# A change to a kernel

A Trainium2 kernel in raw Bass. Each change is traced through the code before it is run; then its result is given, and at the end why.

## The inputs

The reference program's inputs, by name, type and shape:

~~~text
x: float32 [128, 128, 128]
adj: float32 [128, 128, 128]
nodemask: float32 [128, 128]
L0_gnn_W1: float32 [5, 128, 256]
L0_gnn_b1: float32 [5, 256]
L0_gnn_W2: float32 [5, 256, 128]
L0_gnn_b2: float32 [5, 128]
L0_gnn_fusion_w: float32 [5]
L1_gnn_Wq: float32 [128, 128]
L1_gnn_Wk: float32 [128, 128]
L1_gnn_Wv: float32 [128, 128]
L1_gnn_Wo: float32 [128, 128]
L1_gnn_bo: float32 [128]
L2_gnn_W: float32 [128, 128]
L2_gnn_b: float32 [128]
L3_gnn_weight: float32 [5, 128, 128]
L3_gnn_w_ih: float32 [384, 128]
L3_gnn_w_hh: float32 [384, 128]
L3_gnn_b_ih: float32 [384]
L3_gnn_b_hh: float32 [384]
~~~

## The kernel

This version passes the check below. Parts that the changes do not touch are left out, as marked.

~~~python
from contextlib import ExitStack
import concourse.bass as bass
from concourse import mybir
F32 = mybir.dt.float32
F32R = mybir.dt.float32r
ALU = mybir.AluOpType
ACT = mybir.ActivationFunctionType
AX_X = mybir.AxisListType.X
P = 128
GB = 4
NG = 2
W = GB * P
HEADS, DH = 8, 16
NN, NS = 25, 32
GROUPS = [list(range(25)), [0, 1, 2, 3, 4, 5, 6, 7, 8], [0, 9, 10, 11, 12, 13, 14],
          [6, 7, 8, 12, 13, 14], [3, 4, 5, 9, 10, 11]]
NK = len(GROUPS)
PAIR = GB * NG
SLOT = [sum(len(nodes) for nodes in GROUPS[1:c]) for c in range(NK + 1)]
NM = SLOT[NK]
NC = NN + NM
RUNS = [[(0, 1, NN, NN, 0)], [(0, 1, 9, 9, 0)], [(0, 1, 1, 1, 9), (9, 1, 6, 6, 10)], [(6, 2, 6, 3, 16)], [(3, 2, 6, 3, 22)]]
LAYERS = 5
LN_EPS, ADJ_EPS = 1e-5, 1e-6
SCALE = float(DH) ** -0.5
BANKS = 4
PAIRS = GB // 2
PER = dict(
# ... lines 29 to 37 left out
PER_GRU = dict(
    a_bin=1, nm3=1, x3=1, x3t_mm=1, h_first=1, h_mm=LAYERS - 1, h_tok=LAYERS - 1,
# ... lines 40 to 43 left out
LAG = 3
MERGE = dict(
# ... lines 46 to 54 left out
def attention_steps(half):
    at = (1, half)
    out = [(*at, "te", 0), (*at, "x1_t", 0), (*at, "qkv", 0)]
    for w in range(PAIRS):
        out += [(*at, "s", w)]
        for kind, j in (("max", 0), ("max", 1), ("t", 0), ("max", 2), ("t", 1), ("p", 0), ("max", 3), ("t", 2), ("p", 1),
                        ("t", 3), ("p", 2), ("p", 3)):
            out += [(*at, kind, BANKS * w + j)]
        out += [(*at, "a", w)]
    return out + [(*at, "u", 0), (*at, "u", 1), (*at, "n", 0), (*at, "n", 1), (*at, "on", 0), (*at, "wo", 0)]
def first_third_steps(half):
    end, last, pair = (1 - half, 1 - half), (2 - half, 1 - half), (0, 0)
    second = [(*last, "x2_t", 0), (*last, "l2_t", 0), (*last, "l2_agg", 0), (*end, "adj_t", 0), (*end, "l0_add", 0)]
    if half == 0:
        return [(*pair, "l0_deg", 0), (*last, "x2", 0), *second, (*pair, "l0_dinv", 0), (*pair, "l0_mask", 0), (*pair, "l0_row", 0),
                (*pair, "l0_turn", 0), (*pair, "l0_col", 0), (*pair, "l0_nat", 0), (*end, "x1", 0),
                (*pair, "l0_nat2", 0), (*pair, "l0_y", 0), (*pair, "l0_hid", 0), (*pair, "l0_hid", 1)]
    return [(*pair, "l0_z", 0), (*pair, "l0_zt", 0), (*pair, "l0_out", 0), (*last, "x2", 0), (*pair, "l0_fuse", 0),
            *second, (*end, "x1", 0)]
def gated_steps(half):
# ... lines 75 to 77 left out
    for n, (lag, g, layer) in enumerate(slots):
        def step(kind):
            return lag, g, kind, layer
        if n == 0:
# ... lines 82 to 90 left out
        else:
            out += [step("in"), (*other, "end", 0), (*new, "bin", 0), (*new, "x3", 0), step("z"),
                    (*new, "begin", 0), (*other, "out", 0), step("he"), step("h_new")]
    return out
def body_steps(merge):
    out = []
    for half in range(NG):
        threads = dict(A=iter(attention_steps(half)), B=iter(first_third_steps(half)), R=iter(gated_steps(half)))
        out += [(thread, *next(threads[thread])) for thread in merge[half]]
        assert all(next(left, None) is None for left in threads.values())
    return out
BODY = {engine: body_steps(merge) for engine, merge in MERGE.items()}
SLOTS = [(g, k) for thread, _, g, kind, k in BODY["tensor"] if kind == "agg"]
BEFORE = {slot: SLOTS[n - 1] for n, slot in enumerate(SLOTS)}
LAG_OF = {(g, k): lag for thread, lag, g, kind, k in BODY["tensor"] if kind == "agg"}
def gnn_stack_kernel(nc, x, adj, nodemask, W1, b1, W2, b2, fusion_w, Wq, Wk, Wv, Wo, bo, L2W, L2b,
                     Wl, w_ih, w_hh, b_ih, b_hh, out):
    NB = x.shape[0]
    ITERS = NB // (GB * NG)
    with ExitStack() as ctx:
        def sb(name, shape, dt=F32):
            return ctx.enter_context(nc.sbuf_tensor(name, shape, dt))
        def sem(name):
            return ctx.enter_context(nc.semaphore(name))
        S = {name: sem(name) for name in PER}
        SG = {name: [sem(f"{name}_g{g}") for g in range(NG)] for name in PER_GRU}
# ... lines 117 to 124 left out
        adjr_in = [sem(f"adjr_in{g}") for g in range(NG)]
        out_done = [sem(f"out_done{g}") for g in range(NG)]
        def wait(eng, name, it, k):
            eng.wait_ge(S[name], it * PER[name] + k)
        def wait_g(eng, name, g, it, k):
            eng.wait_ge(SG[name][g], it * PER_GRU[name] + k)
        def wait_before(eng, name, it, g):
            if it + g > 0:
                wait(eng, name, it + g - 1, PER[name] // NG * (NG - g))
        def program(eng, engine, steps, begun=(), first=None):
            for kind in begun:
                assert (0, kind) in [(lag, kind) for _, lag, g, kind, k in BODY[engine]]
            for it in range(ITERS + LAG):
                for thread, lag, g, kind, k in BODY[engine]:
                    if 0 <= it - lag < ITERS and not (it == 0 and kind in begun) and (it, it - lag, g, kind) != first:
                        steps(it - lag, g, kind, k)
        ident = sb("ident", [P, P])
        ident_small = sb("ident_small", [P, NS])
        member = sb("member", [P, NK, NS])
        member_p = sb("member_p", [P, NK])
        member_x = sb("member_x", [P, NK, NS])
        block_p = sb("block_p", [P, GB])
        head_p = sb("head_p", [P, HEADS])
        slot_p = sb("slot_p", [P, 2])
        sel = sb("sel", [P, GB, NS])
        grp = sb("grp", [P, NK])
        same = sb("same", [P, NM])
        half_neg = sb("half_neg", [P, NG, NK])
        stage = sb("stage", [P, 18, P])
        wT = sb("wT", [P, 18, P])
        WQ, WK, WV, WO, WL2, WHH, WIH, WL, MASK, BIAS = 0, 1, 2, 3, 4, 5, 8, 11, 16, 17
        comp_hi = sb("comp_hi", [P, LAYERS, 3 * P], F32R)
        comp_lo = sb("comp_lo", [P, LAYERS, 3 * P], F32R)
        whh_hi = sb("whh_hi", [P, 3, P], F32R)
        whh_lo = sb("whh_lo", [P, 3, P], F32R)
# ... lines 160 to 205 left out
        y2 = [sb(f"y2_{g}", [P, GB, P]) for g in range(NG)]
# ... lines 207 to 228 left out
        a_r = sb("a_r", [P, GB, P])
        x3 = [sb(f"x3_{g}", [P, GB, P]) for g in range(NG)]
        a_bin = [sb(f"a_bin_{g}", [P, GB, P]) for g in range(NG)]
        hT = [sb(f"hT_{g}", [P, W]) for g in range(NG)]
        h_tok = [sb(f"h_tok_{g}", [P, GB, P]) for g in range(NG)]
        h_hi = [sb(f"h_hi_{g}", [P, W], F32R) for g in range(NG)]
        h_lo = [sb(f"h_lo_{g}", [P, W], F32R) for g in range(NG)]
        agg_hi = [sb(f"agg_hi_{g}", [P, W], F32R) for g in range(NG)]
        agg_lo = [sb(f"agg_lo_{g}", [P, W], F32R) for g in range(NG)]
        tr = [sb(f"tr_{g}", [P, W]) for g in range(NG)]
        tz = [sb(f"tz_{g}", [P, W]) for g in range(NG)]
        un = [sb(f"un_{g}", [P, W]) for g in range(NG)]
        nn = [sb(f"nn_{g}", [P, W]) for g in range(NG)]
        hd = [sb(f"hd_{g}", [P, W]) for g in range(NG)]
        y4 = [sb(f"y4_{g}", [P, GB, P]) for g in range(NG)]
        x4 = [sb(f"x4_{g}", [P, GB, P]) for g in range(NG)]
        stats4 = [sb(f"stats4_{g}", [P, GB, 6]) for g in range(NG)]
        mv4 = [sb(f"mv4_{g}", [P, GB, 2]) for g in range(NG)]
        ve4 = [sb(f"ve4_{g}", [P, GB]) for g in range(NG)]
        rs4 = [sb(f"rs4_{g}", [P, GB]) for g in range(NG)]
        nm3 = [sb(f"nm3_{g}", [P, GB]) for g in range(NG)]
        nm4 = [sb(f"nm4_{g}", [P, GB]) for g in range(NG)]
        def bank(name):
            return ctx.enter_context(nc.psum_tensor(name, [P, 512], F32))
        Q = [bank(f"Q{j}") for j in range(BANKS)]
        M2, RT, RA, RB = (bank(n) for n in ("M2", "RT", "RA", "RB"))
        LAST = (ITERS - 1, NG - 1)
        def parts(it, g, k):
            if (it, g) == LAST and k >= LAYERS - 2:
                n = k - (LAYERS - 2)
                return [(slice(0, W // 2), (RT, RA, RB), n), (slice(W // 2, W), (Q[1], Q[2], Q[3]), n + 1)]
            return [(slice(0, W), (RT, RA, RB), 0)]
        def graphs(c):
            return range(c.start // P, c.stop // P)
        def cols(t):
            return t[:, :, :].rearrange("p b d -> p (b d)")
        def group_cols(t, c):
            if c == 0:
                return t[:, 0:PAIR * NN].rearrange("p (b n) -> p b n", b=PAIR)
            return t[:, PAIR * NN:PAIR * NC].rearrange("p (b n) -> p b n", b=PAIR)[:, :, SLOT[c]:SLOT[c + 1]]
        def group_slots(c):
            return slice(0, NN) if c == 0 else slice(NN + SLOT[c], NN + SLOT[c + 1])
        def per_graph(v):
            return v.unsqueeze(2).broadcast_to([P, GB, P])
        xr = x.rearrange("b n d -> n b d")
        ar = adj.rearrange("b n m -> n b m")
        outr = out.rearrange("b n d -> n b d")
        SQUARE_DMAS = 5
        WEIGHT_DMAS = 1 + 1 + 1 + 1 + 2
        BIAS_DMAS = 4
        FIRST_DMAS = 3
        def load_packed_x(eng, g, it):
            b0 = it * (NG * GB) + g * GB
            for b in range(GB):
                eng.dma_start(xs[g][NS * b:NS * b + NS, :], x[b0 + b, 0:NS, :]).then_inc(xs_in, 16)
        def load_packed_adj(eng, g, it):
            b0 = it * (NG * GB) + g * GB
            for b in range(GB):
                eng.dma_start(adjc[NS * b:NS * b + NS, g, :], adj[b0 + b, 0:NS, 0:NS]).then_inc(small_in, 16)
        block = ctx.enter_context(nc.Block())
        @block.sync
        def _(sp):
# ... lines 291 to 298 left out
            for h in range(2):
                sp.dma_start(W2s[:, :, h, :], W2[:, h * P:(h + 1) * P, :].rearrange("g e d -> e g d")).then_inc(first_in, 16)
            for i, w in enumerate((Wq, Wk, Wv, Wo, L2W)):
                sp.dma_start(stage[:, i, :], w).then_inc(w_first, 16)
            sp.dma_start(stage[:, WHH:WHH + 3, :], w_hh.rearrange("(c p) d -> p c d", p=P)).then_inc(w_in, 16)
            sp.dma_start(stage[:, WIH:WIH + 3, :], w_ih.rearrange("(c p) d -> p c d", p=P)).then_inc(w_in, 16)
            sp.dma_start(stage[:, WL:WL + LAYERS, :], Wl.rearrange("l c d -> c l d")).then_inc(w_in, 16)
            sp.dma_start(stage[:, MASK, :], nodemask).then_inc(w_in, 16)
            sp.dma_start(bo_row[:, :], bo.partition_broadcast(P)).then_inc(w_in, 16)
            sp.dma_start(l2b_row[:, :], L2b.partition_broadcast(P)).then_inc(w_in, 16)
            def load_small(g, it):
                if it == 0:
                    return
                wait(sp, "y_mm", it - 1, 1)
                load_packed_adj(sp, g, it)
                load_packed_x(sp, g, it)
            def load(g, it):
                b0 = it * (NG * GB) + g * GB
                if g:
                    wait(sp, "adj_t", it, g)
                    wait(sp, "deg", it, g)
                elif it > 0:
                    wait(sp, "adj_t", it - 1, NG)
                    wait(sp, "deg", it - 1, NG)
                sp.dma_start(adjn[g][:, :, :], ar[:, b0:b0 + GB, :]).then_inc(adj_in[g], 16)
                if it > 0:
                    wait(sp, "x1", it - 1, g + 1)
                sp.dma_start(xin[g][:, :, :], xr[:, b0:b0 + GB, :]).then_inc(x_in[g], 16)
            def load_again(g, it):
                b0 = it * (NG * GB) + g * GB
                if it > 0:
                    wait_g(sp, "a_bin", g, it - 1, 1)
                sp.dma_start(adjr[g][:, :, :], ar[:, b0:b0 + GB, :]).then_inc(adjr_in[g], 16)
            def store(g, it):
                b0 = it * (NG * GB) + g * GB
                wait_g(sp, "x4", g, it, 2 if (it, g) == LAST else 1)
                sp.dma_start(outr[:, b0:b0 + GB, :], x4[g][:, :, :]).then_inc(out_done[g], 16)
            ORDER = [(0, 0, "small"), (0, 1, "small"), (3, 0, "store"), (2, 1, "again"), (0, 0, "load"),
# ... lines 337 to 352 left out
            for g in range(NG):
                sp.wait_ge(out_done[g], 16 * (ITERS + 1))
        @block.gpsimd
        def _(pool):
            n = [0]
            def after(ins):
                n[0] += 1
                ins.then_inc(w_pool, 1)
                pool.wait_ge(w_pool, n[0])
# ... lines 362 to 386 left out
            def above(m, v):
                return pool.tensor_scalar(v[:, :], m[:, :, 1], 1.0, LN_EPS, ALU.mult, ALU.add)
            def root(v, r):
                return pool.tensor_tensor(r[:, :], v[:, :], half_neg[:, 0, 0:GB], ALU.pow)
            def steps(it, g, kind, k):
                if kind == "l0_deg":
                    wait(pool, "l0_deg", it, 3)
                    pool.tensor_scalar(cols(deg0_z), cols(deg0), 0.0, None, ALU.is_equal).then_inc(S["l0_safe"], 1)
                    wait(pool, "l0_safe", it, 1)
                    pool.tensor_tensor(cols(deg0_s), cols(deg0), cols(deg0_z), ALU.add).then_inc(S["l0_safe"], 1)
                    wait(pool, "l0_safe", it, 2)
                    pool.tensor_tensor(cols(pow0), cols(deg0_s), cols(half_neg), ALU.pow).then_inc(S["l0_pow"], 1)
                elif kind == "l0_add":
                    wait(pool, "ln1", it, 2 * GB * (g + 1))
                    above(mv[g][0], ve[g][0]).then_inc(S["ln1_eps"], 1)
                    wait(pool, "ln1_eps", it, g + 1)
                    root(ve[g][0], rs[g][0]).then_inc(S["ln1_pow"], 1)
                elif kind == "adj_t":
                    wait(pool, "deg", it, g + 1)
                    pool.tensor_scalar(deg_z[g][:, :], deg[g][:, :], 0.0, None, ALU.is_equal).then_inc(S["deg_safe"], 1)
                    wait(pool, "deg_safe", it, 2 * g + 1)
                    pool.tensor_tensor(deg_s[g][:, :], deg[g][:, :], deg_z[g][:, :], ALU.add).then_inc(S["deg_safe"], 1)
                    wait(pool, "deg_safe", it, 2 * g + 2)
                    root(deg_s[g], deg_p[g]).then_inc(S["deg_pow"], 1)
                elif kind == "te":
                    wait(pool, "adj_t", it, g + 1)
                    pool.tensor_scalar(cols(adjTe[g]), cols(adjT[g]), 1.0, ADJ_EPS, ALU.mult, ALU.add).then_inc(S["adj_te"], 1)
                elif kind == "x1_t":
                    wait(pool, "x1", it, g + 1)
                    wait_before(pool, "y2", it, g)
                    pool.tensor_tensor(x1b[g][:, :, :], x1[g][:, :, :], bo_row[:, :].unsqueeze(1).broadcast_to([P, GB, P]), ALU.add)\
                        .then_inc(S["x1_b"], 1)
                elif kind == "wo":
                    wait(pool, "ln2", it, 2 * GB * (g + 1))
                    above(mv[g][1], ve[g][1]).then_inc(S["ln2_eps"], 1)
                    wait(pool, "ln2_eps", it, g + 1)
                    root(ve[g][1], rs[g][1]).then_inc(S["ln2_pow"], 1)
                elif kind == "l2_t":
                    wait(pool, "t_b", it, g + 1)
                    wait(pool, "dinv", it, g + 1)
                    pool.tensor_tensor(t_d[:, :, :], t_b[:, :, :], per_graph(dinv[g][:, :]), ALU.mult).then_inc(S["t_d"], 1)
                elif kind == "l2_agg":
                    wait(pool, "ln3", it, 2 * GB * (g + 1))
                    above(mv[g][2], ve[g][2]).then_inc(S["ln3_eps"], 1)
                    wait(pool, "ln3_eps", it, g + 1)
                    root(ve[g][2], rs[g][2]).then_inc(S["ln3_pow"], 1)
                elif kind == "begin" or (kind == "turn" and k):
                    for c, _, d in parts(it, g, k):
                        wait_g(pool, "h_hi", g, it, k + 1 + d)
                        pool.tensor_tensor(h_lo[g][:, c], hT[g][:, c], h_hi[g][:, c], ALU.subtract).then_inc(SG["h_lo"][g], 1)
                elif kind == "z":
                    for c, _, d in parts(it, g, k):
                        wait_g(pool, "n_act", g, it, k + 1 + d)
                        pool.tensor_tensor(hd[g][:, c], hT[g][:, c], nn[g][:, c], ALU.subtract).then_inc(SG["hd"][g], 1)
                elif kind == "end":
                    wait_g(pool, "ln4", g, it, 2 * GB)
                    above(mv4[g], ve4[g]).then_inc(SG["ln4_eps"][g], 1)
                    wait_g(pool, "ln4_eps", g, it, 1)
                    root(ve4[g], rs4[g]).then_inc(SG["ln4_pow"][g], 1)
            program(pool, "gpsimd", steps)
        @block.scalar
        def _(act):
            def normalise(o, y, r, n, graphs=GB):
                for b in range(graphs):
                    ins = act.activation(o[:, b, :], y[:, b, :], ACT.Identity, bias=n[:, b:b + 1], scale=r[:, b:b + 1])
                return ins
            load_packed_adj(act, 1, 0)
            for g in range(NG):
# ... lines 455 to 457 left out
            def steps(it, g, kind, k):
                n = GB * g + k
                if kind == "l0_y":
                    wait(act, "y_mm", it, 1)
                    act.activation(cols(y_t), M2[:, 0:PAIR * NC], ACT.Copy).then_inc(S["y_t"], 1)
                elif kind == "l0_hid":
                    if it == 0:
                        act.wait_ge(w_evac, 1)
                    wait(act, "w1_mm", it, k + 1)
                    for c in range(NK):
                        ins = act.activation(group_cols(hid_t[:, k, :], c), group_cols(RB if it + k == 0 else M2, c), ACT.Relu,
                                             bias=b1c[:, c, k:k + 1])
                    ins.then_inc(S["hid_t"], 1)
                elif kind == "l0_z":
                    if it == 0:
                        act.wait_ge(zeros_ready, 1)
                    wait(act, "z_mm", it, 1)
                    act.activation(z_t[:, 0, :, 0:NN], M2[:, 0:PAIR * NN].rearrange("p (b n) -> p b n", b=PAIR), ACT.Copy)
                    act.activation(z_t[:, 1, :, 0:NM], M2[:, PAIR * NN:PAIR * NC].rearrange("p (b n) -> p b n", b=PAIR), ACT.Copy)\
                        .then_inc(S["z_t"], 1)
                elif kind == "l0_zt":
                    wait(act, "zt_mm", it, 1)
                    act.activation(z_s[:, :, :, :].rearrange("p c g d -> p (c g d)"), M2[:, :], ACT.Copy).then_inc(S["z_s"], 1)
                elif kind == "l0_out":
                    if it == 0:
                        act.wait_ge(w_fuse, 1)
                    wait(act, "o_mm", it, 1)
                    for c in range(NK):
                        to = f_t[:, 0:PAIR, 0:NN] if c == 0 else o_r[:, :, SLOT[c]:SLOT[c + 1]]
                        ins = act.activation(to, group_cols(M2, c), ACT.Relu, bias=fusion_b2[:, c:c + 1], scale=fusion[:, c:c + 1])
                    ins.then_inc(S["o_relu"], 1)
                elif kind == "adj_t":
                    wait(act, "adjt_mm", it, g + 1)
                    act.activation(cols(adjT[g]), (RT if it + g == 0 else M2)[:, :], ACT.Copy).then_inc(S["adj_t"], 1)
                elif kind == "x1_t":
                    wait(act, "x1t_mm", it, g + 1)
                    act.activation(cols(xT[g]), Q[1][:, :], ACT.Copy).then_inc(S["x1_t"], 1)
                elif kind == "qkv":
                    wait(act, "k_mm", it, g + 1)
                    for i in range(2):
                        act.activation(km[g][:, :, i, :], Q[0][:, :].rearrange("p (b k) -> p b k", b=GB), ACT.Copy,
                                       scale=slot_p[:, i:i + 1]).then_inc(S["k_t"], 1)
                    wait(act, "q_mm", it, g + 1)
                    act.activation(cols(qT[g]), Q[2][:, :], ACT.Copy).then_inc(S["q_t"], 1)
                elif kind == "max":
                    wait(act, "s_neg", it, BANKS * PAIRS * g + k + 1)
# ... lines 504 to 507 left out
                elif kind == "a":
                    wait(act, "av_mm", it, PAIRS * g + k + 1)
                    act.activation(o_ts[:, k, :, :, :].rearrange("p a h q -> p (a h q)"), Q[0][:, :], ACT.Copy).then_inc(S["o_t"], 1)
                elif kind == "on":
                    wait(act, "ont_mm", it, g + 1)
                    act.activation(cols(on_ts), Q[3][:, :], ACT.Copy).then_inc(S["on_t"], 1)
                elif kind == "x2_t":
                    wait(act, "x2t_mm", it, g + 1)
                    act.activation(cols(x2T[g]), M2[:, :], ACT.Copy).then_inc(S["x2_t"], 1)
                elif kind == "begin":
                    if it + g == 0:
                        act.wait_ge(w_evac, 7)
                    wait_g(act, "x3t_mm", g, it, 1)
                    act.activation(hT[g][:, :], RT[:, :], ACT.Copy).then_inc(SG["h_first"][g], 1)
                    wait_g(act, "h_first", g, it, 1)
                    act.activation(h_hi[g][:, :], hT[g][:, :], ACT.Copy).then_inc(SG["h_hi"][g], 1)
                elif kind == "turn" and k:
                    for c, (T, _, _), d in parts(it, g, k):
                        wait_g(act, "h_mm", g, it, k + d)
                        act.activation(cols(h_tok[g])[:, c], T[:, c], ACT.Copy).then_inc(SG["h_tok"][g], 1)
                        wait_g(act, "h_new", g, it, k + parts(it, g, k - 1)[-1 if c.start else 0][2])
                        act.activation(h_hi[g][:, c], hT[g][:, c], ACT.Copy).then_inc(SG["h_hi"][g], 1)
                elif kind == "agg":
                    for c, (T, _, _), d in parts(it, g, k):
                        wait_g(act, "agg_mm", g, it, k + 1 + d)
                        act.activation(agg_hi[g][:, c], T[:, c], ACT.Copy).then_inc(SG["agg_hi"][g], 1)
                elif kind == "r":
                    for c, (_, A, _), d in parts(it, g, k):
                        wait_g(act, "r_mm", g, it, k + 1 + d)
                        act.activation(tr[g][:, c], A[:, c], ACT.Tanh, bias=b_rz[:, 0:1], scale=0.5).then_inc(SG["r_act"][g], 1)
                elif kind == "hn":
                    for c, (_, _, B), d in parts(it, g, k):
                        wait_g(act, "hn_mm", g, it, k + 1 + d)
                        act.activation(un[g][:, c], B[:, c], ACT.Identity, bias=b_hn[:, 0:1]).then_inc(SG["u_act"][g], 1)
                elif kind == "in":
                    for c, _, d in parts(it, g, k):
                        wait_g(act, "rw", g, it, k + 1 + d)
                        act.activation(nn[g][:, c], tr[g][:, c], ACT.Tanh, bias=bih[:, 2:3]).then_inc(SG["n_act"][g], 1)
                elif kind == "z":
                    for c, (_, _, B), d in parts(it, g, k):
                        wait_g(act, "zg_mm", g, it, k + 1 + d)
                        act.activation(tz[g][:, c], B[:, c], ACT.Tanh, bias=b_rz[:, 1:2], scale=0.5).then_inc(SG["z_act"][g], 1)
                elif kind == "out":
                    wait_g(act, "nm4", g, it, 1)
                    act.wait_ge(out_done[g], (it + 1) * 16)
                    normalise(x4[g], y4[g], rs4[g], nm4[g], GB // 2 if (it, g) == LAST else GB).then_inc(SG["x4"][g], 1)
                elif kind == "x3":
                    wait_g(act, "nm3", g, it, 1)
                    normalise(x3[g], y3[g], rs[g][2], nm3[g]).then_inc(SG["x3"][g], 1)
                elif kind == "l2_agg":
                    wait(act, "a_mm", it, g + 1)
                    wait(act, "dinv", it, g + 1)
                    if it + g > 0:
                        wait(act, "y3", it + g - 1, 2 - g)
                    for b in range(GB):
                        ins = act.activation(a_r[:, b, :], M2[:, b * P:(b + 1) * P], ACT.Relu, scale=dinv[g][:, b:b + 1])
                    ins.then_inc(S["a_relu"], 1)
            program(act, "scalar", steps)
        @block.vector
        def _(dve):
            n = [0]
            def after(ins):
                n[0] += 1
                ins.then_inc(w_prep, 1)
                dve.wait_ge(w_prep, n[0])
            L0_PREPARED = ("l0_deg", "l0_dinv", "l0_mask", "l0_row", "l0_turn", "l0_col", "l0_nat", "l0_nat2")
            def moments(y, st, m, mark, reach):
                for b in range(GB):
                    mark(dve.bn_stats(st[:, b, :], y[:, b, :]))
                for b in range(GB):
                    reach(b + 1)
                    mark(dve.bn_aggr(m[:, b, :], st[:, b, :]))
            def front_norm(it, g, j, y):
                name = f"ln{j}"
                moments(y, stats[j - 1], mv[g][j - 1], lambda ins: ins.then_inc(S[name], 1),
                        lambda k: wait(dve, name, it, 2 * GB * g + k))
            def last_norm(it, g):
                moments(y4[g], stats4[g], mv4[g], lambda ins: ins.then_inc(SG["ln4"][g], 1), lambda k: wait_g(dve, "ln4", g, it, k))
            def shift(o, m, r):
                return dve.scalar_tensor_tensor(o[:, :], m[:, :, 0], -1.0, r[:, :], ALU.mult, ALU.mult)
            def normalise(o, y, m, r, first=0):
                for b in range(first, GB):
                    ins = dve.tensor_scalar(o[:, b, :], y[:, b, :], m[:, b, 0:1], r[:, b:b + 1], ALU.subtract, ALU.mult)
                return ins
            def steps(it, g, kind, k):
                n = GB * g + k
# ... lines 594 to 637 left out
                    def add(c, run):
                        first, runs, step, m, at = RUNS[c][run]
                        o = f_t[:, 0:PAIR, first:first + runs * step].rearrange("p b (r n) -> p b r n", r=runs)[:, :, :, 0:m]
                        return dve.tensor_tensor(o, o, o_r[:, :, at:at + runs * m].rearrange("p b (r n) -> p b r n", r=runs), ALU.add)
# ... lines 642 to 663 left out
                elif kind == "x2":
                    wait(dve, "ln2_pow", it, g + 1)
                    normalise(x2[g], y2[g], mv[g][1], rs[g][1]).then_inc(S["x2"], 1)
                    wait(dve, "deg_pow", it, g + 1)
                    dve.scalar_tensor_tensor(dinv[g][:, :], deg[g][:, :], 0.0, deg_p[g][:, :], ALU.not_equal, ALU.mult)\
# ... lines 669 to 673 left out
                elif kind == "max":
                    wait(dve, "s_mm", it, PAIRS * g + k // BANKS + 1)
                    j = k % BANKS
                    dve.tensor_reduce(s_ng[:, j, :], Q[j][:, :].rearrange("p (c k) -> p c k", c=4), AX_X, ALU.max, negate=True)\
                        .then_inc(S["s_neg"], 1)
                    if it + g == 0 and k in (1, 2):
                        evacuate_product(2 + k)
                elif kind == "p":
# ... lines 682 to 697 left out
                elif kind == "wo":
                    wait(dve, "x1_b", it, g + 1)
                    wait(dve, "wo_mm", it, g + 1)
                    dve.tensor_tensor(cols(y2[g]), Q[0][:, :], cols(x1b[g]), ALU.add).then_inc(S["y2"], 1)
                    wait(dve, "y2", it, g + 1)
                    front_norm(it, g, 2, y2[g])
                elif kind == "l2_t":
                    wait(dve, "t_mm", it, g + 1)
                    dve.tensor_tensor(t_b[:, :, :], M2[:, :].rearrange("p (b d) -> p b d", b=GB),
                                      l2b_row[:, :].unsqueeze(1).broadcast_to([P, GB, P]), ALU.add).then_inc(S["t_b"], 1)
                elif kind == "l2_agg":
                    wait(dve, "x2", it, g + 1)
                    wait(dve, "a_relu", it, g + 1)
                    dve.tensor_tensor(cols(y3[g]), cols(a_r), cols(x2[g]), ALU.add).then_inc(S["y3"], 1)
                    wait(dve, "y3", it, g + 1)
                    front_norm(it, g, 3, y3[g])
                elif kind == "bin":
                    dve.wait_ge(adjr_in[g], (it + 1) * 16)
                    dve.tensor_scalar(cols(a_bin[g]), cols(adjr[g]), 0.0, None, ALU.not_equal).then_inc(SG["a_bin"][g], 1)
                elif kind == "x3":
                    wait(dve, "ln3_pow", it, g + 1)
                    shift(nm3[g], mv[g][2], rs[g][2]).then_inc(SG["nm3"][g], 1)
                elif kind == "agg_lo":
                    for c, (T, _, _), d in parts(it, g, k):
                        wait_g(dve, "agg_hi", g, it, k + 1 + d)
                        dve.tensor_tensor(agg_lo[g][:, c], T[:, c], agg_hi[g][:, c], ALU.subtract).then_inc(SG["agg_t"][g], 1)
                elif kind == "hn":
                    for c, _, d in parts(it, g, k):
                        wait_g(dve, "r_act", g, it, k + 1 + d)
                        wait_g(dve, "u_act", g, it, k + 1 + d)
                        dve.scalar_tensor_tensor(un[g][:, c], tr[g][:, c], 1.0, un[g][:, c], ALU.add, ALU.mult).then_inc(SG["rv"][g], 1)
                elif kind == "in":
                    for c, (_, A, _), d in parts(it, g, k):
                        wait_g(dve, "rv", g, it, k + 1 + d)
                        wait_g(dve, "in_mm", g, it, k + 1 + d)
                        dve.tensor_tensor(tr[g][:, c], A[:, c], un[g][:, c], ALU.add).then_inc(SG["rw"][g], 1)
                elif kind == "he":
                    for c, _, d in parts(it, g, k):
                        wait_g(dve, "hd", g, it, k + 1 + d)
                        wait_g(dve, "z_act", g, it, k + 1 + d)
                        dve.scalar_tensor_tensor(hd[g][:, c], tz[g][:, c], 1.0, hd[g][:, c], ALU.add, ALU.mult).then_inc(SG["he"][g], 1)
                elif kind == "h_new":
                    for c, _, d in parts(it, g, k):
                        wait_g(dve, "he", g, it, k + 1 + d)
                        dve.scalar_tensor_tensor(hT[g][:, c], hd[g][:, c], 0.5, nn[g][:, c], ALU.mult, ALU.add).then_inc(SG["h_new"][g], 1)
                elif kind == "end":
                    for n, (c, (T, _, _), _) in enumerate(parts(it, g, LAYERS - 1)):
                        wait_g(dve, "f_mm", g, it, n + 1)
                        for b in graphs(c):
                            graph = it * (NG * GB) + g * GB + b
                            in_graph = wT[:, MASK, graph:graph + 1]
                            ins = dve.scalar_tensor_tensor(y4[g][:, b, :], T[:, b * P:(b + 1) * P], in_graph,
                                                           x3[g][:, b, :], ALU.mult, ALU.add)
                    ins.then_inc(SG["y4"][g], 1)
                    wait_g(dve, "y4", g, it, 1)
                    last_norm(it, g)
                elif kind == "out":
                    wait_g(dve, "ln4_pow", g, it, 1)
                    shift(nm4[g], mv4[g], rs4[g]).then_inc(SG["nm4"][g], 1)
                    if (it, g) == LAST:
                        dve.wait_ge(out_done[g], (it + 1) * 16)
                        normalise(x4[g], y4[g], mv4[g], rs4[g], GB // 2).then_inc(SG["x4"][g], 1)
            def evacuate_product(i):
                dve.wait_ge(w_mm, 7 + i)
                product = [RA, RB, RT, RA, RB][i][:, 0:3 * P]
                after(dve.tensor_copy(comp_hi[:, i, :], product))
                dve.tensor_tensor(comp_lo[:, i, :], product, comp_hi[:, i, :], ALU.subtract).then_inc(w_comp, 1)
            dve.wait_ge(consts_ready, 1)
            after(dve.tensor_reduce(ident_small[:, :], ident[:, :].rearrange("p (b n) -> p n b", b=GB), AX_X, ALU.add))
            steps(0, 0, "l0_deg", 0)
            after(dve.tensor_tensor(member_x[:, :, :], member[:, :, :],
                                    ident_small[:, :].unsqueeze(1).broadcast_to([P, NK, NS]), ALU.mult))
# ... lines 770 to 778 left out
            for kind in L0_PREPARED[1:-1]:
                steps(0, 0, kind, 0)
            dve.wait_ge(fw_in, 16)
            after(dve.tensor_reduce(fw_s[:, 0:1], fw[:, :], AX_X, ALU.max))
            dve.tensor_scalar(fwx[:, :], fw[:, :], fw_s[:, 0:1], None, ALU.subtract).then_inc(w_exp, 1)
            steps(0, 0, "l0_nat2", 0)
            dve.wait_ge(w_mm, 1)
            dve.tensor_copy(wT[:, BIAS, :], RA[:, 0:P]).then_inc(w_evac, 1)
# ... lines 787 to 808 left out
            after(dve.tensor_copy(whh_hi[:, :, :], wT[:, WHH:WHH + 3, :]))
            dve.tensor_tensor(whh_lo[:, :, :], wT[:, WHH:WHH + 3, :], whh_hi[:, :, :], ALU.subtract).then_inc(w_evac, 1)
            steps(0, 0, "x1", 0)
            for i in range(3):
# ... lines 813 to 815 left out
        def _(pe):
            def turn(o, i, rows=P):
                return pe.transpose(o, i, ident[0:rows, 0:rows])
            def turn_weights(first, end):
                pe.wait_ge(w_first, 16 * SQUARE_DMAS)
                if end > WHH:
                    pe.wait_ge(w_in, 16 * WEIGHT_DMAS)
                for i in range(first, end):
                    if i == 16:
                        pe.wait_ge(w_evac, 1)
                    ins = turn([*Q, RA][i // 4][:, (i % 4) * P:(i % 4 + 1) * P], stage[:, i, :])
                    if i % 4 == 3 or i == 16:
                        ins.then_inc(w_mm, 1)
            def multiply_weights(first, end):
                pe.wait_ge(w_evac, 6)
                for i in range(first, end):
                    if i == 2:
                        wait(pe, "adj_t", 0, 1)
                    if i > 2:
                        pe.wait_ge(w_comp, i - 2)
                    pe.matmul([RA, RB, RT, RA, RB][i][:, 0:3 * P], wT[:, WL + i, :], wT[:, WIH:WIH + 3, :].rearrange("p c f -> p (c f)"),
                              start=True, stop=True).then_inc(w_mm, 1)
            def keep_warm(n, o):
                for _ in range(n):
                    turn(o[:, 0:P], ident[:, :])
            def gate(o, l, c, w, g, last, cs, d, it=None):
# ... lines 842 to 847 left out
                for i, (weights, moving) in enumerate(pairs):
                    if last == "r_mm" and i == 3:
                        wait_g(pe, "agg_hi", g, it, l + 1 + d)
                    elif last == "r_mm" and i == 5:
                        wait_g(pe, "agg_t", g, it, l + 1 + d)
                    ins = pe.matmul(o[:, cs], weights, moving[:, cs], start=i == 0, stop=i == len(pairs) - 1)
                ins.then_inc(SG[last][g], 1)
            def slot_before(name, it, g, k):
                g2, k2 = BEFORE[g, k]
                back = LAG_OF[g2, k2] - LAG_OF[g, k] + (SLOTS.index((g, k)) == 0)
                if 0 <= it - back < ITERS:
                    wait_g(pe, name, g2, it - back, k2 + 1)
            def steps(it, g, kind, k):
# ... lines 861 to 932 left out
                elif kind == "qkv":
                    wait(pe, "x1_t", it, g + 1)
                    wait_before(pe, "y2", it, g)
                    pe.matmul(Q[0][:, :], wT[:, WK, :], cols(xT[g]), start=True, stop=True).then_inc(S["k_mm"], 1)
                    pe.matmul(Q[2][:, :], wT[:, WQ, :], cols(xT[g]), start=True, stop=True).then_inc(S["q_mm"], 1)
# ... lines 938 to 977 left out
                elif kind == "on":
                    wait(pe, "o_n", it, PAIRS * g + PAIRS)
                    for j in range(GB):
                        ins = turn(Q[3][:, j * P:(j + 1) * P], o_ns[:, j, :, :].rearrange("p h d -> p (h d)"))
                    ins.then_inc(S["ont_mm"], 1)
                elif kind == "wo":
# ... lines 984 to 987 left out
                elif kind == "x2_t":
                    wait(pe, "x2", it, g + 1)
                    if g == 0 and it + 1 < ITERS:
                        wait(pe, "o_relu", it + 1, 1)
                    for q in range(GB):
                        ins = turn(M2[:, q * P:(q + 1) * P], x2[g][:, q, :])
                    ins.then_inc(S["x2t_mm"], 1)
                elif kind == "l2_t":
# ... lines 996 to 999 left out
                elif kind == "l2_agg":
# ... lines 1001 to 1003 left out
                    ins.then_inc(S["a_mm"], 1)
                elif kind == "begin":
                    if (it, g) == LAST:
                        wait(pe, "a_relu", it, NG)
                        keep_warm(26, M2)
                    wait_g(pe, "x3", g, it, 1)
                    if it + g == 0:
                        pe.wait_ge(w_comp, LAYERS)
                    else:
                        wait_g(pe, "agg_t", 1 - g, it + g - 1, 3)
                    for q in range(GB):
                        ins = turn(RT[:, q * P:(q + 1) * P], x3[g][:, q, :])
                    ins.then_inc(SG["x3t_mm"][g], 1)
                elif kind == "turn" and k:
                    slot_before("agg_t", it, g, k)
                    if k == LAYERS - 2 and it + g > 0:
                        wait_g(pe, "y4", 1 - g, it + g - 1, 1)
                    for c, (T, _, _), d in parts(it, g, k):
                        wait_g(pe, "h_new", g, it, k + parts(it, g, k - 1)[-1 if c.start else 0][2])
                        for q in graphs(c):
                            ins = turn(T[:, q * P:(q + 1) * P], hT[g][:, q * P:(q + 1) * P])
                        ins.then_inc(SG["h_mm"][g], 1)
                elif kind == "agg":
                    src = x3[g] if k == 0 else h_tok[g]
                    for c, (T, _, _), d in parts(it, g, k):
                        if k == 0:
                            wait_g(pe, "a_bin", g, it, 1)
                            wait_g(pe, "h_first", g, it, 1)
                        else:
                            wait_g(pe, "h_tok", g, it, k + d)
                        for q in graphs(c):
                            ins = pe.matmul(T[:, q * P:(q + 1) * P], src[:, q, :], a_bin[g][:, q, :], start=True, stop=True)
                        ins.then_inc(SG["agg_mm"][g], 1)
                elif kind == "r":
                    slot_before("rw", it, g, k)
                    for c, (_, A, _), d in parts(it, g, k):
                        wait_g(pe, "h_hi", g, it, k + 1 + d)
                        wait_g(pe, "h_lo", g, it, k + 1 + d)
                        gate(A, k, 0, 0, g, "r_mm", c, d, it)
                elif kind == "hn":
                    slot_before("z_act", it, g, k)
                    for c, (_, _, B), d in parts(it, g, k):
                        gate(B, k, None, 2, g, "hn_mm", c, d)
                elif kind == "in":
                    for c, (_, A, _), d in parts(it, g, k):
                        wait_g(pe, "r_act", g, it, k + 1 + d)
                        gate(A, k, 2, None, g, "in_mm", c, d)
                elif kind == "z":
                    for c, (_, _, B), d in parts(it, g, k):
                        wait_g(pe, "u_act", g, it, k + 1 + d)
                        gate(B, k, 1, 1, g, "zg_mm", c, d)
                    if (it, g) == LAST and k >= LAYERS - 3:
                        keep_warm(50 if k == LAYERS - 3 else 17, M2)
                elif kind == "end":
                    if it + g < ITERS:
                        wait_g(pe, "agg_t", 1 - g, it + g, 3)
                    for c, (T, _, _), d in parts(it, g, LAYERS - 1):
                        wait_g(pe, "h_new", g, it, LAYERS + d)
                        for q in graphs(c):
                            ins = turn(T[:, q * P:(q + 1) * P], hT[g][:, q * P:(q + 1) * P])
                        ins.then_inc(SG["f_mm"][g], 1)
            pe.wait_ge(consts_ready, 1)
            keep_warm(56, RT)
            pe.wait_ge(consts_ready, 2)
            steps(0, 0, "l0_nat2", 0)
            pe.wait_ge(bias_in, 16 * BIAS_DMAS)
            turn(RA[:, 0:P], stage[:, BIAS, :]).then_inc(w_mm, 1)
            keep_warm(4, RT)
            steps(0, 0, "l0_y", 0)
            keep_warm(5, RT)
            steps(0, 0, "l0_hid", 0)
            steps(0, 0, "l0_hid", 1)
            keep_warm(6, RT)
            turn_weights(0, 5)
            steps(0, 0, "l0_z", 0)
            turn_weights(5, 11)
            steps(0, 0, "l0_zt", 0)
            turn_weights(11, 17)
            steps(0, 0, "l0_out", 0)
            steps(0, 0, "adj_t", 0)
            keep_warm(20, RB)
            steps(0, 0, "l0_add", 0)
            multiply_weights(0, 3)
            keep_warm(24, Q[3])
            steps(0, 0, "x1_t", 0)
            keep_warm(5, Q[3])
            program(pe, "tensor", steps, ("l0_nat2", "l0_y", "l0_hid", "l0_z", "l0_zt", "l0_out", "adj_t", "l0_add"), (1, 0, 0, "x1_t"))
_INS = ['x', 'adj', 'nodemask', 'L0_gnn_W1', 'L0_gnn_b1', 'L0_gnn_W2', 'L0_gnn_b2', 'L0_gnn_fusion_w', 'L1_gnn_Wq',
        'L1_gnn_Wk', 'L1_gnn_Wv', 'L1_gnn_Wo', 'L1_gnn_bo', 'L2_gnn_W', 'L2_gnn_b', 'L3_gnn_weight', 'L3_gnn_w_ih',
        'L3_gnn_w_hh', 'L3_gnn_b_ih', 'L3_gnn_b_hh']
def kernel(**inputs):
# ... lines 1095 to 1100 left out
    for name in _INS:
        a = _np.ascontiguousarray(inputs[name])
        arrays[f"in_{name}_dram"] = a
        args.append(nc.dram_tensor(f"in_{name}_dram", a.shape, _mybir.dt.from_np(a.dtype), kind="ExternalInput").ap())
    args.append(nc.dram_tensor("out_0_dram", inputs["x"].shape, _mybir.dt.float32, kind="ExternalOutput").ap())
# ... lines 1106 to 1109 left out
~~~

## The check

Each version is built for the chip and then run in the instruction-level simulator with its race detector on. The run must end, and the outputs must be finite and agree with the reference within bounds. A version can fail by a data race, a semaphore race, a deadlock, NaN or inf, wrong values, a read of memory that it has not written, or a refusal by the build. The simulator fills memory that was never written with NaN and refuses most reads of bytes that still belong to an earlier tile.

## Change 1, to the kernel above

~~~diff
--- before.py
+++ after.py
@@ -134,10 +134,18 @@
         def program(eng, engine, steps, begun=(), first=None):
             for kind in begun:
                 assert (0, kind) in [(lag, kind) for _, lag, g, kind, k in BODY[engine]]
+            held = {}
             for it in range(ITERS + LAG):
                 for thread, lag, g, kind, k in BODY[engine]:
                     if 0 <= it - lag < ITERS and not (it == 0 and kind in begun) and (it, it - lag, g, kind) != first:
-                        steps(it - lag, g, kind, k)
+                        step = (it - lag, g, kind, k)
+                        if step in HELD.get(engine, {}):
+                            held.setdefault(HELD[engine][step], []).append(step)
+                            continue
+                        steps(*step)
+                        for late in held.pop(step, []):
+                            steps(*late)
+            assert not held, held
         ident = sb("ident", [P, P])
         ident_small = sb("ident_small", [P, NS])
         member = sb("member", [P, NK, NS])
@@ -253,11 +261,22 @@
         Q = [bank(f"Q{j}") for j in range(BANKS)]
         M2, RT, RA, RB = (bank(n) for n in ("M2", "RT", "RA", "RB"))
         LAST = (ITERS - 1, NG - 1)
+        NEAR_LAST = [(ITERS - 2, NG - 1), (ITERS - 1, NG - 2)]
+        HELD = dict(
+            vector={(*NEAR_LAST[0], "end", 0): (*LAST, "x3", 0),
+                    (*NEAR_LAST[1], "end", 0): (*LAST, "h_new", LAYERS - 3), (*NEAR_LAST[1], "out", 0): (*LAST, "agg_lo", LAYERS - 2)},
+            gpsimd={(*NEAR_LAST[1], "end", 0): (*LAST, "turn", LAYERS - 2)},
+            scalar={(*NEAR_LAST[1], "out", 0): (*LAST, "agg", LAYERS - 2)},
+        )
         def parts(it, g, k):
             if (it, g) == LAST and k >= LAYERS - 2:
                 n = k - (LAYERS - 2)
                 return [(slice(0, W // 2), (RT, RA, RB), n), (slice(W // 2, W), (Q[1], Q[2], Q[3]), n + 1)]
             return [(slice(0, W), (RT, RA, RB), 0)]
+        def final_parts(it, g):
+            if (it, g) in NEAR_LAST:
+                return [(slice(0, W), Q[0], 0)]
+            return [(c, banks[0], d) for c, banks, d in parts(it, g, LAYERS - 1)]
         def graphs(c):
             return range(c.start // P, c.stop // P)
         def cols(t):
@@ -430,11 +449,11 @@
                     above(mv[g][2], ve[g][2]).then_inc(S["ln3_eps"], 1)
                     wait(pool, "ln3_eps", it, g + 1)
                     root(ve[g][2], rs[g][2]).then_inc(S["ln3_pow"], 1)
-                elif kind == "begin" or (kind == "turn" and k):
+                elif (kind == "begin" and (it, g) != LAST) or (kind == "turn" and k):
                     for c, _, d in parts(it, g, k):
                         wait_g(pool, "h_hi", g, it, k + 1 + d)
                         pool.tensor_tensor(h_lo[g][:, c], hT[g][:, c], h_hi[g][:, c], ALU.subtract).then_inc(SG["h_lo"][g], 1)
-                elif kind == "z":
+                elif kind == "z" and not ((it, g) == LAST and k >= LAYERS - 2):
                     for c, _, d in parts(it, g, k):
                         wait_g(pool, "n_act", g, it, k + 1 + d)
                         pool.tensor_tensor(hd[g][:, c], hT[g][:, c], nn[g][:, c], ALU.subtract).then_inc(SG["hd"][g], 1)
@@ -518,9 +537,12 @@
                     if it + g == 0:
                         act.wait_ge(w_evac, 7)
                     wait_g(act, "x3t_mm", g, it, 1)
-                    act.activation(hT[g][:, :], RT[:, :], ACT.Copy).then_inc(SG["h_first"][g], 1)
-                    wait_g(act, "h_first", g, it, 1)
-                    act.activation(h_hi[g][:, :], hT[g][:, :], ACT.Copy).then_inc(SG["h_hi"][g], 1)
+                    if (it, g) == LAST:
+                        act.activation(h_hi[g][:, :], RT[:, :], ACT.Copy).then_inc(SG["h_hi"][g], 1)
+                    else:
+                        act.activation(hT[g][:, :], RT[:, :], ACT.Copy).then_inc(SG["h_first"][g], 1)
+                        wait_g(act, "h_first", g, it, 1)
+                        act.activation(h_hi[g][:, :], hT[g][:, :], ACT.Copy).then_inc(SG["h_hi"][g], 1)
                 elif kind == "turn" and k:
                     for c, (T, _, _), d in parts(it, g, k):
                         wait_g(act, "h_mm", g, it, k + d)
@@ -553,6 +575,8 @@
                     normalise(x4[g], y4[g], rs4[g], nm4[g], GB // 2 if (it, g) == LAST else GB).then_inc(SG["x4"][g], 1)
                 elif kind == "x3":
                     wait_g(act, "nm3", g, it, 1)
+                    if it > 0:
+                        wait_g(act, "y4", g, it - 1, 1)
                     normalise(x3[g], y3[g], rs[g][2], nm3[g]).then_inc(SG["x3"][g], 1)
                 elif kind == "l2_agg":
                     wait(act, "a_mm", it, g + 1)
@@ -717,6 +741,14 @@
                 elif kind == "x3":
                     wait(dve, "ln3_pow", it, g + 1)
                     shift(nm3[g], mv[g][2], rs[g][2]).then_inc(SG["nm3"][g], 1)
+                elif kind == "agg_lo" and (it, g, k) == (*LAST, 0):
+                    wait_g(dve, "x3t_mm", g, it, 1)
+                    dve.tensor_copy(hT[g][:, :], RT[:, :]).then_inc(SG["h_first"][g], 1)
+                    wait_g(dve, "h_first", g, it, 1)
+                    wait_g(dve, "h_hi", g, it, 1)
+                    dve.tensor_tensor(h_lo[g][:, :], hT[g][:, :], h_hi[g][:, :], ALU.subtract).then_inc(SG["h_lo"][g], 1)
+                    wait_g(dve, "agg_hi", g, it, 1)
+                    dve.tensor_tensor(agg_lo[g][:, :], RT[:, :], agg_hi[g][:, :], ALU.subtract).then_inc(SG["agg_t"][g], 1)
                 elif kind == "agg_lo":
                     for c, (T, _, _), d in parts(it, g, k):
                         wait_g(dve, "agg_hi", g, it, k + 1 + d)
@@ -732,6 +764,10 @@
                         wait_g(dve, "in_mm", g, it, k + 1 + d)
                         dve.tensor_tensor(tr[g][:, c], A[:, c], un[g][:, c], ALU.add).then_inc(SG["rw"][g], 1)
                 elif kind == "he":
+                    if (it, g) == LAST and k >= LAYERS - 2:
+                        for c, _, d in parts(it, g, k):
+                            wait_g(dve, "n_act", g, it, k + 1 + d)
+                            dve.tensor_tensor(hd[g][:, c], hT[g][:, c], nn[g][:, c], ALU.subtract).then_inc(SG["hd"][g], 1)
                     for c, _, d in parts(it, g, k):
                         wait_g(dve, "hd", g, it, k + 1 + d)
                         wait_g(dve, "z_act", g, it, k + 1 + d)
@@ -741,7 +777,7 @@
                         wait_g(dve, "he", g, it, k + 1 + d)
                         dve.scalar_tensor_tensor(hT[g][:, c], hd[g][:, c], 0.5, nn[g][:, c], ALU.mult, ALU.add).then_inc(SG["h_new"][g], 1)
                 elif kind == "end":
-                    for n, (c, (T, _, _), _) in enumerate(parts(it, g, LAYERS - 1)):
+                    for n, (c, T, _) in enumerate(final_parts(it, g)):
                         wait_g(dve, "f_mm", g, it, n + 1)
                         for b in graphs(c):
                             graph = it * (NG * GB) + g * GB + b
@@ -1016,7 +1052,7 @@
                     ins.then_inc(SG["x3t_mm"][g], 1)
                 elif kind == "turn" and k:
                     slot_before("agg_t", it, g, k)
-                    if k == LAYERS - 2 and it + g > 0:
+                    if k == LAYERS - 2 and it + g > 0 and (it, g) != LAST:
                         wait_g(pe, "y4", 1 - g, it + g - 1, 1)
                     for c, (T, _, _), d in parts(it, g, k):
                         wait_g(pe, "h_new", g, it, k + parts(it, g, k - 1)[-1 if c.start else 0][2])
@@ -1029,6 +1065,7 @@
                         if k == 0:
                             wait_g(pe, "a_bin", g, it, 1)
                             wait_g(pe, "h_first", g, it, 1)
+                            wait_g(pe, "h_hi", g, it, 1)
                         else:
                             wait_g(pe, "h_tok", g, it, k + d)
                         for q in graphs(c):
@@ -1055,9 +1092,13 @@
                     if (it, g) == LAST and k >= LAYERS - 3:
                         keep_warm(50 if k == LAYERS - 3 else 17, M2)
                 elif kind == "end":
-                    if it + g < ITERS:
+                    if (it, g) == NEAR_LAST[0]:
+                        wait(pe, "y2", ITERS - 1, NG)
+                    elif (it, g) == NEAR_LAST[1]:
+                        wait_g(pe, "y4", 1 - g, it - 1, 1)
+                    elif it + g < ITERS:
                         wait_g(pe, "agg_t", 1 - g, it + g, 3)
-                    for c, (T, _, _), d in parts(it, g, LAYERS - 1):
+                    for c, T, d in final_parts(it, g):
                         wait_g(pe, "h_new", g, it, LAYERS + d)
                         for q in graphs(c):
                             ins = turn(T[:, q * P:(q + 1) * P], hT[g][:, q * P:(q + 1) * P])
~~~

### Trace

1. The hunks, in order.
   - `program` gains `held`: a step named in `HELD[engine]` is queued and run after its anchor.
   - `HELD` and `NEAR_LAST` are new. They delay vector, gpsimd and scalar steps of (ITERS-2,1) and (ITERS-1,0).
   - `final_parts` sends the final transposes of NEAR_LAST to bank Q[0].
   - Pool drops `h_lo` at `begin` of LAST, and `hd` of LAST for k = 3, 4.
   - ScalarE `begin` of LAST makes `h_hi` straight from RT. Its `x3` step also waits on `y4`.
   - VectorE gains a LAST layer 0 `agg_lo` branch (hT, h_lo, agg_lo) and an `hd` loop in `he`. Its `end` uses `final_parts`.
   - PE drops the `y4` wait at LAST `turn` 3, adds an `h_hi` wait at `agg` 0, and changes the waits and bank of `end`.

2. Where do the two ends sit? PE `begin` waits for `agg_t` 3 of the other group, and the old `end` waited for `agg_t` of `1 - g` at `it + g`, also 3. So end(ITERS-2,1) shares a slot with layer 2 of (ITERS-1,0), next to LAST `begin`. end(ITERS-1,0) lies in LAST's layer 2 slot. The body gives the order `in, end, bin, x3, z, begin, out, he, h_new`. `gated_steps` and `MERGE` are partly left out, so the interleaving between threads is not visible.

3. Are the anchors later than the held steps? VectorE end(ITERS-2,1) → LAST x3 is later in the same run. end(ITERS-1,0) → LAST h_new 2 is in the same slot, later. out(ITERS-1,0) → LAST agg_lo 3 is in the next slot, so end still precedes out. Pool end → LAST turn 3 and ScalarE out → LAST agg 3 are later too. `assert not held` is satisfied, and `HELD` is defined before `program` is called.

4. Can ScalarE `x3` of LAST block for ever on `y4[1]`, value ITERS-1? VectorE issues `nm3`, then the held end. That end needs `f_mm` from PE. PE end(ITERS-2,1) waits for `y2` of (ITERS-1, NG), which comes from attention at lag 1, a body earlier. LAST `x3` itself depends on that y2 through x2 and y3. PE end needs nothing from ScalarE x3, so no cycle arises. The wait also protects x3[1], still read by the delayed end.

5. Pool end(ITERS-2,1) is not held, yet it waits for `ln4`, now produced after VectorE x3, which waits for `ln3_pow` from Pool `l2_agg` LAST. If Pool's list had end before that l2_agg, this would be a cycle. The order is in the omitted `MERGE` lines and is not settled here. No printed line shows the bad order.

6. The late chain with real numbers: PE end(ITERS-1,0) waits for `y4[1]` = (ITERS-2)+1, so Q[0]'s earlier contents have been read. VectorE end follows h_new 2. Pool turn 3 waits for both h_hi halves (4, 5) made by ScalarE turn 3, then its end waits for `ln4`, which comes from VectorE's end behind h_new 2. VectorE out after agg_lo 3 needs ScalarE agg 3, which precedes ScalarE's held out; `ln4_pow` comes from Pool. ScalarE out then needs `nm4`. Each dependency points backwards, so this chain drains.

7. Is Q[0] free at its first use? Its last attention reader is VectorE's `y2` addition, and PE waits for that with count NG. The split layers use Q[1], Q[2], Q[3], while keep_warm uses M2. The two ends are separated by y4. Each writes 512 fp32 columns, one bank.

8. Is RT safe at LAST turn 3 without the y4 wait? f for (ITERS-1,0) is no longer in RT. The remaining reader is agg_lo 2. The kept `h_new` wait of 3 follows gates that waited for `agg_t` 3, so RT has been read. (ITERS-1,0) turn 3 keeps its y4[1] wait, which VectorE meets right after LAST x3.

9. LAST layer 0. PE's x3 transposes increment `x3t_mm`. ScalarE copies RT to h_hi, and VectorE copies RT to hT, then subtracts h_hi after waits on both `h_first` and `h_hi`. PE agg 0 waits for both, so neither reader can meet its write to RT. Counts stay at one each. h_lo[1] and hT[1] have old PE readers; matmuls complete in order, and x3t_mm is after them. VectorE's h_lo is issued before it waits on agg_hi, and PE r comes after agg, so no cycle appears.

10. Do the two RT reads meet? Both wait only for `x3t_mm`. VectorE first passes h_new 2 of the other group; nothing orders its copy against ScalarE's activation. The Trainium skill's PSUM page says that VectorE and ScalarE reads of one bank and quadrant can raise a collision on hardware, reads against reads included. So this pair is a real silicon hazard. Two reads do not change bytes, however, and a race on contents needs a write. Whether the simulator's detector counts two reads as a bank conflict is not shown. This stays the riskiest access.

11. LAST `hd` on VectorE, layers 3 and 4: the loop waits for n_act (4, 5 and 6, 7), writes both halves, and increments hd to the same values. The `he` loop then waits for them. ScalarE `in` depends on VectorE `in`, already issued. Pool's last hd increment (3) was awaited by he 2, so increments from two engines to one semaphore are ordered. The same holds for `h_lo`: the old Pool value was awaited by PE before x3t_mm, and Pool's next one follows h_new 0, after PE awaited VectorE's. `h_first` moves from ScalarE to VectorE, again behind x3t_mm.

12. Values and operands: h_hi is rounded from RT instead of an exact fp32 copy of it, so the number is the same. The copy PSUM to SBUF is legal on VectorE, and each tensor_tensor has at most one PSUM input. `final_parts` gives d = 1, 2 for LAST, matching h_new counts 6 and 7, and d = 0 for the others. SBUF does not grow.

13. Weighing: no write is left unordered and every count agrees. Two risks remain: the read-read pair on RT, unordered between VectorE and ScalarE, and the unseen Pool order. The riskiest new write reuse is RT under agg 0, closed by `wait_g(pe, "h_hi", g, it, 1)` together with the h_first wait. The forecast is a pass, with a bank conflict as the first alternative and a deadlock second.

Verdict before the run: it passes the check (chance of passing: 64 in 100).

### Result

The version failed with a data race.

~~~text
PsumBankConflict: PSUM bank conflict (core 0): DVE READ(RT) and the earlier Activation READ(RT) both use PSUM bank 5, partitions 0-31, and nothing orders them: the earlier instruction is Activation instruction #3073 and engine DVE is only synchronized with Activation instructions through #3072.
Prior Instruction I-7340 : ACT Activation wait:S[x3t_mm_g1]>=16 out=[dt.float32r@h_hi_1_set:[[512, 128], [1, 512]]] in=[dt.float32@RT_set:[[512, 128], [1, 512]], 0, 1, 0] func=ActivationFunctionType.Copy  update:S[h_hi_g1]++1
Current Instruction I-14503 : DVE TensorCopy wait:S[x3t_mm_g1]>=16 out=[dt.float32@hT_1_set:[[512, 128], [1, 512]]] in=[dt.float32@RT_set:[[512, 128], [1, 512]]]  update:S[h_first_g1]++1
~~~

## Trying a fix

Step 10 already found this pair: Activation #3073 is the `h_hi` copy out of RT at LAST `begin`, DVE's TensorCopy fills `hT`, and both wait only for `x3t_mm_g1` 16. DVE knows Activation through #3072, so its `h_hi` wait must come before its copy.

~~~diff
--- before.py
+++ after.py
@@ -744,7 +744,7 @@
                 elif kind == "agg_lo" and (it, g, k) == (*LAST, 0):
                     wait_g(dve, "x3t_mm", g, it, 1)
+                    wait_g(dve, "h_hi", g, it, 1)
                     dve.tensor_copy(hT[g][:, :], RT[:, :]).then_inc(SG["h_first"][g], 1)
                     wait_g(dve, "h_first", g, it, 1)
-                    wait_g(dve, "h_hi", g, it, 1)
                     dve.tensor_tensor(h_lo[g][:, :], hT[g][:, :], h_hi[g][:, :], ALU.subtract).then_inc(SG["h_lo"][g], 1)
                     wait_g(dve, "agg_hi", g, it, 1)
~~~

The `h_hi` increment comes with the completion of ScalarE's read of RT, so the DVE copy now follows it. ScalarE needs only `x3t_mm` for that read and nothing from the copy, so no cycle appears, and every count stays the same. PE still waits for both reads before it overwrites RT. The main risk is a later conflict in the split layers or the delayed ends that this stop hid; their printed waits look complete, so a pass is likely. Chance of passing: 87 in 100.

The patched version passed the check.

The run confirms that moving the `h_hi` wait ahead of the VectorE copy clears the conflict and that no further fault follows under the check; it says nothing of a chip, where the patched version was not run. This cures the fault with one order edge. It gives up the overlap of the two RT reads, which was itself the hazard, and keeps the rest of the change.

## Why change 1 failed

Two engines may not access one PSUM bank and quadrant at once, reads against reads included; the message and the Trainium skill's PSUM page agree. Before the change ScalarE alone read RT here and made `h_hi` from `hT` in SBUF.

On a chip, an overlap would raise `PSUM_COLLISION`, status 1004, and colliding readers mostly get wrong data; an overlap on any given run is not certain.

The trace in hindsight. Step 10 had the fault: "nothing orders its copy against ScalarE's activation". It then set it aside with "a race on contents needs a write" and "Two reads do not change bytes". The page that it cited says that colliding reads mostly return wrong data, so the bytes in PSUM were the wrong test. With the `h_hi` wait printed below the copy, a failure by a bank conflict on RT was the better forecast.

Step 9 asked only whether the readers could meet PE's later write to RT, not each other. Step 13's "no write is left unordered" repeated the wrong test.

The possible Pool cycle of step 5 rests on an order left out. The patched version keeps those lines, and its pass shows that they do not deadlock under the check.

To carry over. When a change leaves two engines accessing one PSUM bank and quadrant, as the two RT reads by ScalarE and VectorE do here, check that the second access starts only after the first has completed, reads against reads included; a shared wait on the PE producer does not order them.
